# A change to a kernel

A Trainium2 kernel in raw Bass. Each change is traced through the code before it is run; then its result is given, and at the end why.

## The inputs

From the reference program:

~~~python
kernel_name = 'mk_metaformer_d1_conv_nchw384_r2_16ce35'
~~~

The reference program's inputs, by name, type and shape:

~~~text
x: float32 [16, 192, 32, 32]
L0_conv_temperature: float32 [8, 1, 1]
L0_conv_qkv_w: float32 [576, 192]
L0_conv_qkv_b: float32 [576]
L0_conv_proj_w: float32 [192, 192]
L0_conv_proj_b: float32 [192]
L0_ffn_gate_w: float32 [192, 4]
L0_ffn_gate_b: float32 [4]
L0_ffn_w1: float32 [4, 192, 768]
L0_ffn_b1: float32 [4, 768]
L0_ffn_w2: float32 [4, 768, 192]
L0_ffn_b2: float32 [4, 192]
~~~

## The kernel

This version passes the check below. Parts that the changes do not touch are left out, as marked.

~~~python
from contextlib import ExitStack
import concourse.bass as bass
from concourse import mybir
F32 = mybir.dt.float32
F16 = mybir.dt.float16
I32 = mybir.dt.int32
ALU = mybir.AluOpType
ACT = mybir.ActivationFunctionType
AX = mybir.AxisListType
B, C, NTOK = 16, 192, 1024
NH, HD = 8, 24
P = 128
HC = C // 2
NT = NTOK // P
HALF = 512
QKV = 3 * C
QCOLS = QKV // 2
NE, HID = 4, 4 * C
# ... lines 19 to 24 left out
PAIRS = [(a, b) for a in range(NE) for b in range(a + 1, NE)]
NPAIR = len(PAIRS)
SLOT = 4
TROWS = SLOT * P
CAP = B * NTOK
NTILE = (B * NTOK + NPAIR * (TROWS - 1)) // TROWS
ID, GATE, MEAN, RSTD, ROW = C, C + 1, C + 3, C + 4, C + 8
# ... lines 32 to 48 left out
LN1_EPS, LN2_EPS, NORM_EPS = 1e-6, 1e-5, 1e-12
MAGIC = 1597463007.0
PRODUCTS = [(0, 0, P), (1, 1, P), (2, 2, P), (0, 3, P), (1, 4, P)]
class Steps:
    def __init__(self, eng, sem, base=0):
        self.eng, self.sem, self.base, self.n = eng, sem, base, 0
    def mark(self, ins):
        ins.then_inc(self.sem, 1)
        self.n += 1
        return self.n
    def wait(self, n):
        self.eng.wait_ge(self.sem, self.base + n)
    def now(self, ins):
        self.wait(self.mark(ins))
# ... lines 63 to 71 left out
def mean_and_var(eng, steps, stats, mean, var, t, eps, done=None):
    steps.mark(eng.tensor_tensor(mean, stats[:, :, 1], stats[:, :, 4], ALU.add))
    steps.mark(eng.tensor_tensor(t, stats[:, :, 1], stats[:, :, 4], ALU.subtract))
    steps.now(eng.tensor_tensor(var, stats[:, :, 2], stats[:, :, 5], ALU.add))
    steps.mark(eng.tensor_scalar(mean, mean, 0.5, 0.0, ALU.mult, ALU.add))
    steps.mark(eng.tensor_scalar(t, t, 0.5, 0.0, ALU.mult, ALU.add))
    steps.now(eng.tensor_scalar(var, var, 1.0 / C, eps, ALU.mult, ALU.add))
    steps.now(eng.tensor_tensor(t, t, t, ALU.mult))
    last = eng.tensor_tensor(var, var, t, ALU.add)
    if done is None:
        steps.now(last)
    else:
        last.then_inc(done, 1)
class Mlp:
    def __init__(self, nc, ctx):
        def sb(name, shape, dt=F32):
            return ctx.enter_context(nc.sbuf_tensor(name, shape, dt))
        self.ident = sb("ident", [P, P])
        self.ident16 = sb("ident16", [P, P], F16)
        self.table = sb("table", [P, 3, NTILE], I32)
# ... lines 92 to 95 left out
        self.rows = nc.dram_tensor("sorted_rows", [NPAIR * CAP, ROW], F32, kind="Internal").ap()
        self.pack = nc.dram_tensor("expert_pack", [NE, P, PACK], F32, kind="Internal").ap()
        self.y_tokens = nc.dram_tensor("y_tokens", [B * NTOK + TROWS, C], F32, kind="Internal").ap()
    def stage(self, nc, ctx):
        def sb(name, shape, dt=F32):
            return ctx.enter_context(nc.sbuf_tensor(name, shape, dt))
# ... lines 102 to 115 left out
        self.x_tok = tokens[:, 2 * NTOK:].rearrange("p (t c) -> p t c", t=NT)
# ... lines 117 to 120 left out
    def load_small(self, dma, proj_b, gate_w, gate_b):
# ... lines 122 to 127 left out
        dma(self.bias_g[:, :], gate_b.rearrange("(a e) -> a e", a=1).to_broadcast([P, NE])).then_inc(self.s_bl, 16)
    def pack_biases(self, dma, b1, b2):
        for e in range(NE):
# ... lines 131 to 134 left out
            dma(self.pack[e, :, BIAS2:PACK], b2[e:e + 1, :].to_broadcast([P, C])).then_inc(self.s_pack, 16)
# ... lines 136 to 141 left out
    def load_expert(self, sp, e, w1, w2):
        for s, (lo, hi, at) in enumerate(((0, P, 0), (P, C, 0), (64, C, 0))):
            sp.dma_start(self.stage1[at:at + hi - lo, s, :], w1[e, lo:hi, :]).then_inc(self.s_load, 16)
        sp.dma_start(self.stage1[64:P, 1, :], w1[e, 0:64, :]).then_inc(self.s_load, 16)
        sp.dma_start(self.stage2[:, :, :], w2[e].rearrange("(k p) c -> p k c", p=P)).then_inc(self.s_load, 16)
    def split_piece(self, dve, e, i):
# ... lines 148 to 160 left out
                       (b[:, :, :], w2[:, e, 0, :, :], w2[:, e, 1, :, :]))[i - 2]
        dve.scalar_tensor_tensor(lo, src, WSCALE, hi, ALU.mult, ALU.subtract).then_inc(self.s_split, 1)
def post_order():
    out = []
# ... lines 165 to 184 stand in the diff
            jobs[u].append(("u", r))
            jobs[u + 1].append(("v", r))
        if r >= 2:
            jobs[u + 1].append(("q", r - 2))
# ... lines 189 to 211 stand in the diff
    if isinstance(img, int) and img == -1:
        return kind in "qkn"
    if isinstance(img, int) and img == B:
        return kind == "b"
    return kind in "qn"
# ... lines 217 to 225 stand in the diff
    def sem(name):
        return ctx.enter_context(nc.semaphore(name))
    x_img = x.rearrange("b (k c) h w -> b c k (h w)", k=2)
    mlp.stage(nc, ctx)
    ident, ident16 = mlp.ident, mlp.ident16
    ones = sb("ones", [P, P])
# ... lines 232 to 235 left out
    bias_proj = sb("bias_proj", [P, C])
# ... lines 237 to 241 left out
    x_in, x_tok = mlp.x_in, mlp.x_tok
    x_res = sb("x_res", [P, 2, NT, C])
    stats = sb("stats", [P, NT, 6])
    mean = sb("mean", [P, NT])
    var = sb("var", [P, NT])
    rstd = sb("rstd", [P, NT])
# ... lines 248 to 255 left out
    minus_half = sb("minus_half", [P, 2 * NH])
# ... lines 257 to 263 left out
    rows = sb("rows", [P, NT, ROW])
    rows_x1, rows_mean, rows_rstd, rows_id = rows[:, :, 0:C], rows[:, :, MEAN], rows[:, :, RSTD], rows[:, :, ID]
# ... lines 266 to 271 left out
    dots = sb("dots", [P, NT, NE])
    stats2 = sb("stats2", [P, NT, 6])
    var2 = sb("var2", [P, NT])
    tmp2 = sb("tmp2", [P, NT])
    logits = sb("logits", [P, NT, NE])
    top = sb("top", [P, NT])
    expo = sb("expo", [P, NT, NE])
    lower = sb("lower", [P, NE, NE])
    beats = sb("beats", [P, NT, NE, NE])
    ties = sb("ties", [P, NT, NE, NE])
    rank = sb("rank", [P, NT, NE])
    unmask = sb("unmask", [P, NT, NE])
    total = sb("total", [P, NT])
    part = sb("part", [P, NT])
    gates = sb("gates", [P, NT, NE])
    pick = sb("pick", [P, NT, 2])
    member = sb("member", [P, NPAIR, NT])
    carry = sb("carry", [P, NPAIR, NT])
    upto = sb("upto", [P, NPAIR, NT])
    counts = sb("counts", [P, 2 * NPAIR], F16)
    pair_base = sb("pair_base", [P, NPAIR])
    place = sb("place", [P, NPAIR])
    spot = sb("spot", [P, NT, NPAIR])
    index_f = sb("index_f", [P, NT])
    index = sb("index", [P, NT], I32)
# ... lines 297 to 299 left out
    pair_cols = sb("pair_cols", [P, 2, NPAIR])
    held = sb("held", [P, NPAIR])
    ntile = sb("ntile", [P, NPAIR])
    ntile_i = sb("ntile_i", [P, NPAIR], I32)
    tile_end = sb("tile_end", [P, NPAIR])
    tile_beg = sb("tile_beg", [P, NPAIR])
    last_row = sb("last_row", [P, NPAIR])
    flat = sb("probs", [P, PRING * NTOK])
    probs = flat[:, :].rearrange("p (r n) -> p r n", r=PRING)
    tile_d, tile_in, tile_v = (flat[:, i * NTOK:i * NTOK + NTILE * NPAIR].rearrange("p (i c) -> p i c", c=NPAIR) for i in range(3))
    tile_row, tile_a, tile_b = (flat[:, (3 + i) * NTOK:(3 + i) * NTOK + NTILE] for i in range(3))
# ... lines 311 to 315 left out
    ps_m = ctx.enter_context(nc.psum_tensor("ps_m", [P, 2, HALF], F32))
# ... lines 317 to 322 left out
    s_scatter = sem("s_scatter")
    s_carry = sem("s_carry")
# ... lines 325 to 331 left out
    s_x = sem("s_x")
    with nc.Block() as block:
        @block.sync
        def _(sp):
# ... lines 336 to 341 left out
            sp.dma_start(bias_qkv[:, :], qkv_b.rearrange("(a n) -> a n", a=1).to_broadcast([P, QKV])).then_inc(s_bload, 16)
            sp.dma_start(bias_proj[:, :], proj_b.rearrange("(a n) -> a n", a=1).to_broadcast([P, C])).then_inc(s_bload, 16)
            sp.dma_start(temps[:, :], temp.rearrange("h a b -> (a b) h").to_broadcast([P, NH])).then_inc(s_bload, 16)
            sp.wait_ge(s_fill, 4)
            for c in range(NPAIR):
                sp.dma_start(mlp.rows[c * CAP:c * CAP + TROWS, :].rearrange("(p s) w -> p s w", s=SLOT),
                             rows[:, 0:SLOT, :]).then_inc(s_filled, 16)
# ... lines 349 to 359 left out
        def _(pool):
# ... lines 361 to 383 left out
            pool.memset(counts[:, :], 0.0).then_inc(s_carry, 1)
# ... lines 385 to 391 left out
            pool.wait_ge(s_filled, 16 * NPAIR)
            fill.now(pool.tensor_copy(rows_id, iota_i[:, :]))
            pool.dma_start(mlp.y_tokens[B * NTOK:B * NTOK + P, :], rows[:, 0, 0:C]).then_inc(s_scatter, 16 * NT)
        @block.tensor
        def _(pe):
# ... lines 397 to 399 left out
            for s, lo in ((0, 0), (1, P), (2, 64)):
                for j in range(WJ):
                    if n >= 2:
                        pe.wait_ge(s_wt_free, n - 1)
                    pe.transpose(ps_m[:, n % 2, 0:HC], w_src[:, j, lo:lo + P], ident[0:HC, 0:HC]).then_inc(s_wt, 1)
# ... lines 405 to 420 left out
        def _(dve):
# ... lines 422 to 439 left out
            for s in range(3):
                for j in range(WJ):
                    dve.wait_ge(s_wt, n + 1)
                    at = j * HC + (NE if j * HC >= QKV else 0)
# ... lines 444 to 452 left out
            dve.tensor_tensor(bias_gx[:, :, :], mlp.half_g[:, :, :],
                              mlp.half_b[:, :].unsqueeze(2).to_broadcast([HC, 2, NE]), ALU.mult).then_inc(s_wgc, 1)
# ... lines 455 to 467 left out
    s_job_done = sem("s_job_done")
# ... lines 469 to 475 left out
    s_pre = sem("s_pre")
    s_var = sem("s_var")
    s_rstd = sem("s_rstd")
    s_res = sem("s_res")
# ... lines 480 to 485 stand in the diff
    s_logit = sem("s_logit")
    s_exp = sem("s_exp")
    s_count = sem("s_count")
    s_rows = sem("s_rows")
    s_index = sem("s_index")
    s_table = sem("s_table")
    def wait_taken(eng, img, job):
        n = job if isinstance(job, int) else jobs_of(img).index(job)
        if n < 0:
            img, n = img - 1, n + len(jobs_of(img - 1))
        scalar = on_scalar(img, jobs_of(img)[n][0])
        eng.wait_ge(s_job_act if scalar else s_job_done,
                    jobs_before(img, scalar) + count(img, jobs_of(img)[:n + 1], scalar))
    def job_bank(img, n):
        if isinstance(img, int) and img == B and n % 6 >= 2:
            return ps_s[:, (n % 6 - 2) // 2, n % 2, :]
        return ps_m[:, n % 2, :]
    def sp_image(sp, img):
        if not isinstance(img, int) or img + 2 < B:
            sp.wait_ge(s_job, jobs_before(img) + jobs_of(img).index(("x", NT - 1)) + 1)
            nxt = img + 2 if isinstance(img, int) else (img + 2) % B
            sp.dma_start(x_in[:, :, :], x_img[nxt]).then_inc(s_x, 16)
        if isinstance(img, int) and img == B - 1:
# ... lines 509 to 515 stand in the diff
                mlp.load_expert(sp, e, mlp_args[2], mlp_args[4])
                if e:
                    mlp.store_expert(sp, e - 1)
            mlp.store_expert(sp, NE - 1)
    def scores(pe, img, par, u):
        g, m, j = u // (UNITS // 2), u % (UNITS // 2) // GH, u % GH
        h = g * GH + j
        if u == 0:
            pe.wait_ge(s_ones, 4)
            last = jobs_of(img - 1)
            for kind in "qk":
                wait_taken(pe, img, last.index((kind, NT - 1)) - len(last))
# ... lines 528 to 543 left out
        mm.then_inc(s_pv, 1)
    def products(pe, out, rows_t, cols):
        for i, (c, w, rows) in enumerate(PRODUCTS):
            mm = pe.matmul(out, rows_t[0:rows, c, :], w_all[0:rows, w, cols], start=(i == 0), stop=(i == 4))
        return mm
    def pe_job(pe, img, par, n, job):
        kind, t = job
        bank = job_bank(img, n)
        if isinstance(img, int) and img == B and n == 2:
            pe.wait_ge(s_probs, UNITS * B)
        elif isinstance(img, int) and img == B and n > 2:
            if n >= 6:
                wait_taken(pe, img, n - 6)
        elif not (isinstance(img, int) and img == -1 and n < 2):
            wait_taken(pe, img, n - 2)
        tile = slice(t * P, (t + 1) * P)
# ... lines 560 to 570 left out
        elif kind in "uv":
# ... lines 572 to 576 left out
        elif kind in "qk":
# ... lines 578 to 584 left out
        elif kind == "a":
            if t == 0:
                pe.wait_ge(s_o, 4 * img)
            for g in range(2):
                mm = pe.transpose(bank[:, g * P:(g + 1) * P], o_sb[:, 1 - par, g, tile], ident[:, :])
        elif kind == "b":
            pe.wait_ge(s_o_lo, NT * (img - 1) + t + 1)
            b16 = bank.bitcast(F16)
# ... lines 593 to 599 stand in the diff
            pe.wait_ge(s_carry, B + 1)
            mm = pe.matmul(bank[:, 0:NPAIR], ones16[:, :], counts[:, NPAIR:2 * NPAIR], start=True, stop=True)
        else:
# ... lines 603 to 605 left out
    def pe_image(pe, img, par, attend=True):
        n = 0
        for u in range(UNITS):
            if attend:
                scores(pe, img, par, u)
            if u in PV_AT and u >= PV_LAG and attend:
                pv(pe, img, par, (u - PV_LAG) // 2)
            elif u in PV_AT and u < PV_LAG and has_post(img):
                pv(pe, img - 1, 1 - par, PVS + (u - PV_LAG) // 2)
            for job in jobs_at(img, u):
                pe_job(pe, img, par, n, job)
                n += 1
    def act_image(act, img, par, attend=True):
        n = 0
        for u in range(UNITS):
            if attend:
                act.wait_ge(s_scores, UNITS * img + u + 1)
                if not (isinstance(img, int) and UNITS * img + u < PRING):
# ... lines 624 to 632 stand in the diff
                    act.wait_ge(s_job, jobs_before(img) + n + 1)
                if scalar and kind in "nb":
                    act.activation((xn_t if kind == "n" else o_t)[:, t % 2, :, :].rearrange("p k n -> p (k n)"),
                                   bank.bitcast(F16)[:, 0:3 * P], ACT.Copy).then_inc(s_job_act, 1)
                elif scalar:
                    act.activation(stacks[1 - par][0:KROWS, "qk".index(kind), :, t * P:(t + 1) * P],
                                   bank.bitcast(F16)[0:KROWS, :].rearrange("p (h n) -> p h n", h=NH),
                                   ACT.Copy).then_inc(s_job_act, 1)
                n += 1
# ... lines 642 to 648 stand in the diff
        dve.wait_ge(s_job, jobs_before(img) + n + 1)
        if not (isinstance(img, int) and img == -1 and n == 0):
# ... lines 651 to 658 stand in the diff
            dve.scalar_tensor_tensor(qk[:, t, :, :].rearrange("p h d -> p (h d)")[:, 0:QCOLS], bank[:, 0:QCOLS],
                                     1.0 / WSCALE, bias_qkv[:, 0:QCOLS], ALU.mult, ALU.add).then_inc(s_job_done, 1)
        elif kind == "v":
            dve.tensor_scalar(gx[:, t, :], bank[:, QCOLS:QCOLS + NE], 1.0 / WSCALE, None, ALU.mult)
# ... lines 663 to 667 left out
        elif kind in "qk":
            dve.tensor_copy(stacks[nxt][0:KROWS, "qk".index(kind), :, t * P:(t + 1) * P],
                            bank.bitcast(F16)[0:KROWS, :].rearrange("p (h n) -> p h n", h=NH)).then_inc(s_job_done, 1)
# ... lines 671 to 680 left out
            dve.tensor_tensor(hi.rearrange("p (h d) -> p h d", d=HD), o[:, :, 0:HD], rec,
                              ALU.mult).then_inc(s_job_done, 1)
        elif kind == "b":
# ... lines 684 to 790 stand in the diff
    def split_rows(dve, img, t, pre):
        if t == 0:
            dve.wait_ge(s_rstd, img + 2)
# ... lines 794 to 800 left out
        dve.tensor_tensor(xn_split[:, t % 2, C:2 * C], xn[:, :], xn_split[:, t % 2, 0:C],
                          ALU.subtract).then_inc(s_xn, 1)
    def head_norms(dve, img, t, pre):
# ... lines 804 to 807 left out
        dve.tensor_reduce(sumsq[:, t, :], qk_sq[:, :, :], AX.X, ALU.add).then_inc(s_sumsq, 1)
    def split_heads(dve, img, t, pre, part):
# ... lines 810 to 817 left out
        elif part == 1:
            if t >= QRING:
                wait_taken(dve, img, ("k", t - QRING))
            pre.mark(dve.tensor_copy(qs[:, :, 0:4:2, :], q2))
            pre.now(dve.tensor_copy(ks[:, :, 0:2, :], k2))
# ... lines 823 to 841 stand in the diff
            for kind, t in jobs_at(img, u):
                if kind == "a":
                    wait_taken(pool, img, ("a", t))
                    pool.tensor_tensor(o_split[:, t % 2, C:2 * C], o_norm[:, t % 2, :], o_split[:, t % 2, 0:C],
                                       ALU.subtract).then_inc(s_o_lo, 1)
            if has_pre(img) and u - 1 in ROUNDS[:NT]:
# ... lines 848 to 865 stand in the diff
        for u in range(UNITS):
            if u in TAKE_AT and has_post(img):
                take_o(dve, img - 1, 1 - par, 1, TAKE_AT.index(u))
            if u - UNITS // 2 in TAKE_AT and attend:
# ... lines 870 to 876 stand in the diff
                    dve.wait_ge(s_probs, UNITS * (B - 1))
                    dve.wait_ge(s_sumsq, NT * B)
# ... lines 879 to 892 stand in the diff
                    pre.now(dve.tensor_tensor(gx_res[:, 1 - par, :, :], gx[:, :, :],
                                              const_gx[:, :].unsqueeze(1).to_broadcast([P, NT, NE]), ALU.add))
                if u == X_UNITS[-1] + 1:
# ... lines 896 to 902 left out
                if v == 1 and 0 <= r < NT:
                    head_norms(dve, img, r, pre)
                if v in (0, 2, 3) and 0 < r <= NT:
                    split_heads(dve, img, r - 1, pre, (0, 2, 3).index(v))
# ... lines 907 to 913 stand in the diff
        @block.sync
# ... lines 915 to 923 stand in the diff
        @block.tensor
# ... lines 925 to 951 stand in the diff
        @block.vector
# ... lines 953 to 961 stand in the diff
LAG = 2
HBUF, HSPLIT = 3, 4
XN_AT, CAST_AT, SUB_AT, N_AT = 3, 4, 5, 6
ACC_AT, ADD_AT, SCATTER_ROWS_AT = 9, (8, 2), 4
TILE_PRE_STEPS = 3 * SLOT + 1
# ... lines 967 to 972 left out
def expert_stage(nc, ctx, mlp):
    def sb(name, shape, dt=F32):
        return ctx.enter_context(nc.sbuf_tensor(name, shape, dt))
    def sem(name):
        return ctx.enter_context(nc.semaphore(name))
    ident16 = mlp.ident16
    packs = sb("packs", [P, 2, 2, PACK])
    rows = sb("tile_rows", [P, 2, SLOT, ROW])
# ... lines 981 to 996 left out
    s_job_done = sem("m_job_done")
# ... lines 998 to 1023 left out
    def load_rows(sp, i):
        first = sp.value_load(mlp.table[0:1, 0, i:i + 1], min_val=0, max_val=NPAIR * CAP - TROWS)
        sp.dma_start(rows[:, i % 2, :, :],
                     mlp.rows[bass.ds(first, TROWS), :].rearrange("(p s) w -> p s w", s=SLOT)).then_inc(s_row[i % 2], 16)
    def load_pack(sp, i, slot):
        e = sp.value_load(mlp.table[0:1, 1 + slot, i:i + 1], min_val=0, max_val=NE - 1)
        sp.dma_start(packs[:, i % 2, slot, :],
                     mlp.pack[bass.ds(e, 1), :, :].rearrange("a p w -> (a p) w")).then_inc(s_pack[i % 2][slot], 16)
# ... lines 1032 to 1065 left out
    def pe_tile(pe, tile, par, main=True):
# ... lines 1067 to 1094 left out
    def pool_tile(pool, tile, par, main=True):
        for n in range(STEPS):
            if has_last(tile) and n == SCATTER_ROWS_AT:
                wait_rows(pool, tile - 1)
            if main:
# ... lines 1100 to 1102 left out
                pool.tensor_tensor(h_split[:, n % HSPLIT, 1, :], h_f32[:, n % HBUF, :], h_split[:, n % HSPLIT, 0, :],
                                   ALU.subtract).then_inc(s_h, 1)
            if has_last(tile) and SCATTER_ROWS_AT <= n < SCATTER_ROWS_AT + SLOT:
                put_rows(pool, tile - 1, 1 - par, n - SCATTER_ROWS_AT)
    def add_expert(dve, tile, par, slot, own):
# ... lines 1108 to 1110 left out
        for t in range(SLOT):
            ins = dve.scalar_tensor_tensor((y_sb if slot else acc)[:, par, t, :],
# ... lines 1113 to 1118 left out
    def start_acc(dve, tile, nxt, pre):
        for slot in range(2):
            dve.wait_ge(s_pack[nxt][slot], loaded(tile + 1))
        for slot in range(2):
            for t in range(SLOT):
                ins = dve.scalar_tensor_tensor(acc[:, nxt, t, :], bias2(nxt, slot), rows[:, nxt, t, GATE + slot:GATE + slot + 1],
# ... lines 1125 to 1131 left out
    def dve_tile(dve, tile, par, main=True):
        nxt = 1 - par
        pre = Steps(dve, s_pre, TILE_PRE_STEPS * (tile + 1))
# ... lines 1135 to 1225 left out
def output_stage(nc, ctx, mlp, out):
    def sb(name, shape, dt=F32):
        return ctx.enter_context(nc.sbuf_tensor(name, shape, dt))
    def sem(name):
        return ctx.enter_context(nc.semaphore(name))
# ... lines 1231 to 1294 left out
        mlp = Mlp(nc, both)
# ... lines 1296 to 1299 left out
def kernel(**inputs):
# ... lines 1301 to 1305 left out
    for name in _INS:
        a = _np.ascontiguousarray(inputs[name])
        arrays[f"in_{name}_dram"] = a
        args.append(nc.dram_tensor(f"in_{name}_dram", a.shape, mybir.dt.from_np(a.dtype), kind="ExternalInput").ap())
    for i, (shape, dtype) in enumerate(_OUTS):
        dt = mybir.dt.from_np(_np.dtype(dtype))
        args.append(nc.dram_tensor(f"out_{i}_dram", shape, dt, kind="ExternalOutput").ap())
# ... lines 1313 to 1315 left out
~~~

## The check

Each version is built for the chip and then run in the instruction-level simulator with its race detector on. The run must end, and the outputs must be finite and agree with the reference within bounds. A version can fail by a data race, a semaphore race, a deadlock, NaN or inf, wrong values, a read of memory that it has not written, or a refusal by the build. The simulator fills memory that was never written with NaN and refuses most reads of bytes that still belong to an earlier tile.

## Change 1, to the kernel above

~~~diff
--- before.py
+++ after.py
@@ -165,20 +165,17 @@
     for r in range(NT + 2):
         out += [(k, r - lag) for lag, k in enumerate("abc") if 0 <= r - lag < NT]
     return out
-X_UNITS = tuple(range(NT))
-ROUNDS = tuple(range(13, 63, 5))
-EARLY_POST = tuple(range(6, 13))
-POST_SLOTS = [(2, 3, 4)] * 5 + [(2, 3)] + [()] * (NT - 4)
-ROUTE_AT = {"stats": 43, "rstd": 45, "logits": 47, "exp": 48, "gates": 49, "classes": 51, "rows": 53}
-PLACE_AT, TABLE_AT, GX_AT = 52, 54, 56
-SCATTER_AT = tuple(range(54, 54 + NT))
-def unit_jobs():
-    post = iter(post_order())
+X_UNITS = tuple(range(2, NT + 2))
+ROUNDS = tuple(range(14, 64, 5))
+POST_UNITS = tuple(range(16, 64, 2))
+LATE_POST_UNITS = tuple(range(20, 44))
+EARLY_ROUTE = {"stats": 1, "rstd": 2, "logits": 5, "exp": 6, "gates": 9, "classes": 12, "pairs": 14, "place": 16, "put": 18}
+LATE_ROUTE = {"stats": 45, "rstd": 46, "logits": 48, "exp": 49, "gates": 50, "classes": 52, "pairs": 53, "place": 58, "put": 60}
+TABLE_AT, GX_AT = 59, 63
+def unit_jobs(post_units):
     jobs = {u: [] for u in range(UNITS)}
     for t, u in enumerate(X_UNITS):
         jobs[u].append(("x", t))
-    for u in EARLY_POST:
-        jobs[u].append(next(post))
     jobs[ROUNDS[0] - 1].append(("n", 0))
     for r, u in enumerate(ROUNDS):
         if r < NT:
@@ -189,23 +186,34 @@
             jobs[u + 3].append(("k", r - 2))
         if r + 1 < NT:
             jobs[u + 2].append(("n", r + 1))
-        for v in POST_SLOTS[r]:
-            jobs[u + v].append(next(post))
-    jobs[PLACE_AT].append(("r", 0))
+    for job, u in zip(post_order(), post_units):
+        jobs[u].append(job)
+    jobs[EARLY_ROUTE["place"]].append(("r", 0))
+    jobs[LATE_ROUTE["place"]].append(("r", 1))
     jobs[TABLE_AT].append(("z", 0))
-    assert next(post, None) is None and jobs[ROUNDS[NT + 1] + 3][-1] == ("k", NT - 1)
     return jobs
-JOBS = unit_jobs()
+JOBS, LATE_JOBS = unit_jobs(POST_UNITS), unit_jobs(LATE_POST_UNITS)
 PRE_STEPS = 66 + NT
-POST_STEPS = 43 + NT
+POST_STEPS = 2 * NT - 1
+ROUTE_STEPS = 36
 TABLE_STEPS = 20
 def has_pre(img):
     return not isinstance(img, int) or img + 1 < B
 def has_post(img):
     return not isinstance(img, int) or img >= 1
+def routes(img):
+    out = []
+    if not isinstance(img, int) or 2 <= img < B:
+        out.append((EARLY_ROUTE, img - 1))
+    if isinstance(img, int) and img >= B - 1:
+        out.append((LATE_ROUTE, img))
+    return out
 def jobs_at(img, u):
-    last = isinstance(img, int) and img == B
-    return [(k, t) for k, t in JOBS.get(u, []) if (last if k == "z" else has_post(img) if k in "abcr" else has_pre(img))]
+    late = isinstance(img, int) and img >= B - 1
+    early = not isinstance(img, int) or 2 <= img < B
+    runs = {"a": has_post(img), "b": has_post(img), "c": has_post(img), "z": isinstance(img, int) and img == B}
+    return [(k, t) for k, t in (LATE_JOBS if late else JOBS)[u]
+            if ((early, late)[t] if k == "r" else runs.get(k, has_pre(img)))]
 def jobs_of(img):
     return [j for u in range(UNITS) for j in jobs_at(img, u)]
 def on_scalar(img, kind):
@@ -217,9 +225,9 @@
 def count(img, jobs, scalar=None):
     return sum(scalar is None or on_scalar(img, k) == scalar for k, _ in jobs)
 def jobs_before(img, scalar=None):
-    if isinstance(img, int) and img <= 1 or isinstance(img, int) and img == B:
+    if isinstance(img, int):
         return sum(count(i, jobs_of(i), scalar) for i in range(-1, img))
-    return jobs_before(1, scalar) + count(2, jobs_of(2), scalar) * (img - 1)
+    return jobs_before(3, scalar) + count(3, jobs_of(3), scalar) * (img - 3)
 def attention_phase(nc, ctx, mlp, mlp_args, x, temp, qkv_w, qkv_b, proj_w, proj_b, x1_tokens):
     def sb(name, shape, dt=F32):
         return ctx.enter_context(nc.sbuf_tensor(name, shape, dt))
@@ -480,6 +488,7 @@
     s_sumsq = sem("s_sumsq")
     s_inv = sem("s_inv")
     s_post = sem("s_post")
+    s_route = sem("s_route")
     s_o_lo = sem("s_o_lo")
     s_var2 = sem("s_var2")
     s_rstd2 = sem("s_rstd2")
@@ -509,7 +518,7 @@
             sp.wait_ge(s_job, jobs_before(B - 1))
             sp.wait_ge(s_x, 16 * (B + 1))
             sp.wait_ge(s_xn, NT * B)
-            sp.wait_ge(s_res, B)
+            sp.wait_ge(s_res, NT // 2 * B)
             for e in range(NE):
                 if e:
                     sp.wait_ge(mlp.s_split, WPIECES * e)
@@ -593,7 +602,7 @@
             for k in range(3):
                 mm = pe.transpose(b16[:, k * P:(k + 1) * P], o_split[:, t % 2, k * P:(k + 1) * P], ident16[:, :])
         elif kind == "r":
-            pe.wait_ge(s_count, img)
+            pe.wait_ge(s_count, routes(img)[-1 if t else 0][1])
             pe.matmul(bank[:, 0:NPAIR], before16[:, :], counts[:, 0:NPAIR], start=True, stop=False)
             mm = pe.matmul(bank[:, 0:NPAIR], ones16[:, :], counts[:, NPAIR:2 * NPAIR], start=False, stop=True)
         elif kind == "z":
@@ -624,9 +633,10 @@
                     act.wait_ge(s_pv, PVS * img + 2 * ((u - PRING) // GH) + 2)
                 act.activation(probs[:, u % PRING, :], ps_s[:, u % 2, :, :].rearrange("p f n -> p (f n)"),
                                ACT.Exp).then_inc(s_probs, 1)
-            if has_post(img) and u == ROUTE_AT["exp"]:
-                act.wait_ge(s_logit, img)
-                act.activation(expo[:, :, :], logits[:, :, :], ACT.Exp).then_inc(s_exp, 1)
+            for at, number in routes(img):
+                if u == at["exp"]:
+                    act.wait_ge(s_logit, number)
+                    act.activation(expo[:, :, :], logits[:, :, :], ACT.Exp).then_inc(s_exp, 1)
             for kind, t in jobs_at(img, u):
                 scalar, bank = on_scalar(img, kind), job_bank(img, n)
                 if scalar:
@@ -642,7 +652,7 @@
     def take_o(dve, img, par, g, f):
         dve.wait_ge(s_pv, PVS * img + PVS // 2 * (g + 1) - 1 + f)
         dve.tensor_copy(o_sb[:, par, g, f * HALF:(f + 1) * HALF], ps_o[:, f, :]).then_inc(s_o, 1)
-    def dve_job(dve, img, par, n, job, pre, post):
+    def dve_job(dve, img, par, n, job, pre, post, route):
         kind, t = job
         done = jobs_before(img, False) + count(img, jobs_of(img)[:n], False)
         bank = job_bank(img, n)
@@ -651,8 +661,8 @@
             dve.wait_ge(s_job_done, done)
         nxt = 1 - par
         if kind == "x":
-            if t == 0 and not (isinstance(img, int) and img == -1):
-                dve.wait_ge(s_res, img + 1)
+            if t % 2 == 0 and not (isinstance(img, int) and img == -1):
+                dve.wait_ge(s_res, NT // 2 * img + t // 2 + 1)
             dve.bn_stats(stats[:, t, :], bank[:, 0:C])
             dve.tensor_copy(x_tok[:, t, :], bank[:, 0:C]).then_inc(s_job_done, 1)
         elif kind == "u":
@@ -684,107 +694,106 @@
             dve.tensor_copy(o_t[:, t % 2, :, :].rearrange("p k n -> p (k n)"),
                             bank.bitcast(F16)[:, 0:3 * P]).then_inc(s_job_done, 1)
         elif kind == "r":
-            post.now(dve.tensor_tensor(place[:, :], bank[:, 0:NPAIR], pair_base[:, :], ALU.add))
+            route.now(dve.tensor_tensor(place[:, :], bank[:, 0:NPAIR], pair_base[:, :], ALU.add))
             dve.tensor_tensor(counts[:, NPAIR:2 * NPAIR], counts[:, NPAIR:2 * NPAIR], counts[:, 0:NPAIR],
                               ALU.add).then_inc(s_carry, 1)
             by_pair = lambda v: v[:, :, :].rearrange("p c t -> p t c")
-            post.now(dve.tensor_tensor(spot[:, :, :], by_pair(upto), place[:, :].unsqueeze(1).to_broadcast([P, NT, NPAIR]),
+            route.now(dve.tensor_tensor(spot[:, :, :], by_pair(upto), place[:, :].unsqueeze(1).to_broadcast([P, NT, NPAIR]),
                                        ALU.add))
-            post.now(dve.tensor_tensor(spot[:, :, :], spot[:, :, :], by_pair(member), ALU.mult))
+            route.now(dve.tensor_tensor(spot[:, :, :], spot[:, :, :], by_pair(member), ALU.mult))
             dve.tensor_reduce(index_f[:, :], spot[:, :, :], AX.X, ALU.add).then_inc(s_job_done, 1)
             dve.wait_ge(s_job_done, done + 1)
-            if not (isinstance(img, int) and img == 1):
-                dve.wait_ge(s_scatter, 16 * NT * img)
+            dve.wait_ge(s_scatter, 16 * NT * routes(img)[-1 if t else 0][1])
             dve.tensor_copy(index[:, :], index_f[:, :]).then_inc(s_index, 1)
         elif kind == "z":
-            tile_table(dve, bank, post)
+            tile_table(dve, bank, route)
         else:
             if t == 0:
                 dve.wait_ge(s_scatter, 16 * NT * img)
                 if not has_pre(img):
-                    dve.wait_ge(s_res, img)
+                    dve.wait_ge(s_res, NT // 2 * img)
             scale = 1.0 / (WSCALE * OSCALE)
             dve.scalar_tensor_tensor(dots[:, t, :], bank[:, C:C + NE], scale, gx_res[:, nxt, t, :], ALU.mult, ALU.add)
             dve.scalar_tensor_tensor(rows_x1[:, t, :], bank[:, 0:C], scale, x_res[:, nxt, t, :],
                                      ALU.mult, ALU.add).then_inc(s_job_done, 1)
             if t >= 1:
                 post.mark(dve.bn_stats(stats2[:, t - 1, :], rows_x1[:, t - 1, :]))
-    def row_stats(dve, img, post):
-        wait_taken(dve, img, ("c", NT - 1))
-        post.now(dve.bn_stats(stats2[:, NT - 1, :], rows_x1[:, NT - 1, :]))
-        mean_and_var(dve, post, stats2, rows_mean, var2[:, :], tmp2[:, :], LN2_EPS, s_var2)
-    def row_logits(dve, img, post):
+    def row_stats(dve, number, route):
+        dve.wait_ge(s_post, POST_STEPS * number)
+        route.now(dve.bn_stats(stats2[:, NT - 1, :], rows_x1[:, NT - 1, :]))
+        mean_and_var(dve, route, stats2, rows_mean, var2[:, :], tmp2[:, :], LN2_EPS, s_var2)
+    def row_logits(dve, number, route):
         bc = lambda v: v.unsqueeze(2).to_broadcast([P, NT, NE])
-        dve.wait_ge(s_rstd2, img)
-        post.now(dve.tensor_tensor(logits[:, :, :], dots[:, :, :], bc(rows_rstd), ALU.mult))
-        post.now(dve.tensor_tensor(logits[:, :, :], logits[:, :, :],
+        dve.wait_ge(s_rstd2, number)
+        route.now(dve.tensor_tensor(logits[:, :, :], dots[:, :, :], bc(rows_rstd), ALU.mult))
+        route.now(dve.tensor_tensor(logits[:, :, :], logits[:, :, :],
                                    mlp.bias_g[:, :].unsqueeze(1).to_broadcast([P, NT, NE]), ALU.add))
-        post.now(dve.tensor_reduce(top[:, :], logits[:, :, :], AX.X, ALU.max))
+        route.now(dve.tensor_reduce(top[:, :], logits[:, :, :], AX.X, ALU.max))
         dve.tensor_tensor(logits[:, :, :], logits[:, :, :], bc(top[:, :]), ALU.subtract).then_inc(s_logit, 1)
-    def row_gates(dve, img, post):
-        dve.wait_ge(s_exp, img)
+    def row_gates(dve, number, route):
+        dve.wait_ge(s_exp, number)
         p_i = expo[:, :, :].unsqueeze(3).to_broadcast([P, NT, NE, NE])
         p_j = expo[:, :, :].unsqueeze(2).to_broadcast([P, NT, NE, NE])
-        post.mark(dve.tensor_reduce(total[:, :], expo[:, :, :], AX.X, ALU.add))
-        post.mark(dve.tensor_tensor(beats[:, :, :, :], p_j, p_i, ALU.is_gt))
-        post.now(dve.tensor_tensor(ties[:, :, :, :], p_j, p_i, ALU.is_equal))
-        post.now(dve.tensor_tensor(ties[:, :, :, :], ties[:, :, :, :],
+        route.mark(dve.tensor_reduce(total[:, :], expo[:, :, :], AX.X, ALU.add))
+        route.mark(dve.tensor_tensor(beats[:, :, :, :], p_j, p_i, ALU.is_gt))
+        route.now(dve.tensor_tensor(ties[:, :, :, :], p_j, p_i, ALU.is_equal))
+        route.now(dve.tensor_tensor(ties[:, :, :, :], ties[:, :, :, :],
                                    lower[:, :, :].unsqueeze(1).to_broadcast([P, NT, NE, NE]), ALU.mult))
-        post.now(dve.tensor_tensor(beats[:, :, :, :], beats[:, :, :, :], ties[:, :, :, :], ALU.add))
-        post.now(dve.tensor_reduce(rank[:, :, :], beats[:, :, :, :], AX.X, ALU.add))
-        post.mark(dve.tensor_scalar(unmask[:, :, :], rank[:, :, :], 2.0, None, ALU.is_ge))
-        post.now(dve.tensor_scalar(rank[:, :, :], rank[:, :, :], 2.0, None, ALU.is_lt))
-        post.now(dve.tensor_tensor(gates[:, :, :], expo[:, :, :], rank[:, :, :], ALU.mult))
-        post.now(dve.tensor_reduce(part[:, :], gates[:, :, :], AX.X, ALU.add))
-        post.now(dve.scalar_tensor_tensor(part[:, :], total[:, :], 1e-9, part[:, :], ALU.mult, ALU.add))
-        post.now(dve.reciprocal(part[:, :], part[:, :]))
-        post.now(dve.tensor_tensor(gates[:, :, :], gates[:, :, :], part[:, :].unsqueeze(2).to_broadcast([P, NT, NE]),
+        route.now(dve.tensor_tensor(beats[:, :, :, :], beats[:, :, :, :], ties[:, :, :, :], ALU.add))
+        route.now(dve.tensor_reduce(rank[:, :, :], beats[:, :, :, :], AX.X, ALU.add))
+        route.mark(dve.tensor_scalar(unmask[:, :, :], rank[:, :, :], 2.0, None, ALU.is_ge))
+        route.now(dve.tensor_scalar(rank[:, :, :], rank[:, :, :], 2.0, None, ALU.is_lt))
+        route.now(dve.tensor_tensor(gates[:, :, :], expo[:, :, :], rank[:, :, :], ALU.mult))
+        route.now(dve.tensor_reduce(part[:, :], gates[:, :, :], AX.X, ALU.add))
+        route.now(dve.scalar_tensor_tensor(part[:, :], total[:, :], 1e-9, part[:, :], ALU.mult, ALU.add))
+        route.now(dve.reciprocal(part[:, :], part[:, :]))
+        route.now(dve.tensor_tensor(gates[:, :, :], gates[:, :, :], part[:, :].unsqueeze(2).to_broadcast([P, NT, NE]),
                                    ALU.mult))
-    def row_classes(dve, img, post):
+    def row_classes(dve, number, route):
         chosen = rank[:, :, :].rearrange("p t e -> p e t")
         c = 0
         for a in range(NE - 1):
             n = NE - 1 - a
-            post.mark(dve.tensor_tensor(member[:, c:c + n, :], chosen[:, a:a + 1, :].to_broadcast([P, n, NT]),
+            route.mark(dve.tensor_tensor(member[:, c:c + n, :], chosen[:, a:a + 1, :].to_broadcast([P, n, NT]),
                                         chosen[:, a + 1:NE, :], ALU.mult))
             c += n
-        post.wait(post.n)
-        post.now(dve.tensor_tensor_scan(upto[:, :, :].rearrange("p c t -> p (c t)"),
+        route.wait(route.n)
+        route.now(dve.tensor_tensor_scan(upto[:, :, :].rearrange("p c t -> p (c t)"),
                                         carry[:, :, :].rearrange("p c t -> p (c t)"),
                                         member[:, :, :].rearrange("p c t -> p (c t)"), 0.0, ALU.mult, ALU.add))
-        dve.wait_ge(s_carry, img)
+        dve.wait_ge(s_carry, number)
         dve.tensor_copy(counts[:, 0:NPAIR], upto[:, :, NT - 1]).then_inc(s_count, 1)
-    def row_pairs(dve, img, post):
-        post.mark(dve.tensor_tensor(pick[:, :, 0:1], gates[:, :, 2:3], unmask[:, :, 1:2], ALU.mult))
-        post.now(dve.tensor_tensor(pick[:, :, 1:2], gates[:, :, 1:2], unmask[:, :, 2:3], ALU.mult))
-        post.now(dve.tensor_tensor(pick[:, :, :], pick[:, :, :], gates[:, :, 1:3], ALU.add))
-        post.now(dve.tensor_tensor(pick[:, :, :], pick[:, :, :], unmask[:, :, 0:4:3], ALU.mult))
-        post.mark(dve.tensor_tensor(rows[:, :, GATE:GATE + 2], pick[:, :, :], gates[:, :, 0:4:3], ALU.add))
+    def row_pairs(dve, number, route):
+        route.mark(dve.tensor_tensor(pick[:, :, 0:1], gates[:, :, 2:3], unmask[:, :, 1:2], ALU.mult))
+        route.now(dve.tensor_tensor(pick[:, :, 1:2], gates[:, :, 1:2], unmask[:, :, 2:3], ALU.mult))
+        route.now(dve.tensor_tensor(pick[:, :, :], pick[:, :, :], gates[:, :, 1:3], ALU.add))
+        route.now(dve.tensor_tensor(pick[:, :, :], pick[:, :, :], unmask[:, :, 0:4:3], ALU.mult))
+        route.mark(dve.tensor_tensor(rows[:, :, GATE:GATE + 2], pick[:, :, :], gates[:, :, 0:4:3], ALU.add))
         dve.tensor_scalar(rows_id, rows_id, 1.0 * NTOK, None, ALU.add).then_inc(s_rows, 1)
-    def tile_table(dve, bank, post):
+    def tile_table(dve, bank, route):
         by_tile = lambda v: v.unsqueeze(1).to_broadcast([P, NTILE, NPAIR])
         number = iota_t[:, :].unsqueeze(2).to_broadcast([P, NTILE, NPAIR])
         dve.tensor_copy(held[:, :], bank[:, 0:NPAIR]).then_inc(s_job_done, 1)
         dve.wait_ge(s_job_done, jobs_before(B, False) + count(B, jobs_of(B), False))
-        post.mark(dve.tensor_scalar(last_row[:, :], held[:, :], -1.0 * TROWS, None, ALU.add))
-        post.now(dve.tensor_scalar(ntile[:, :], held[:, :], TROWS - 1.0, None, ALU.add))
-        post.now(dve.tensor_copy(ntile_i[:, :], ntile[:, :]))
-        post.now(dve.tensor_scalar(ntile_i[:, :], ntile_i[:, :], TROWS.bit_length() - 1, None, ALU.logical_shift_right))
-        post.now(dve.tensor_copy(ntile[:, :], ntile_i[:, :]))
-        post.now(dve.tensor_tensor_scan(tile_end[:, :], ones[:, 0:NPAIR], ntile[:, :], 0.0, ALU.mult, ALU.add))
-        post.now(dve.tensor_tensor(tile_beg[:, :], tile_end[:, :], ntile[:, :], ALU.subtract))
-        post.mark(dve.tensor_tensor(tile_in, number, by_tile(tile_end[:, :]), ALU.is_lt))
-        post.now(dve.tensor_tensor(tile_d, number, by_tile(tile_beg[:, :]), ALU.subtract))
-        post.now(dve.scalar_tensor_tensor(tile_in, tile_d, 0.0, tile_in, ALU.is_ge, ALU.mult))
-        post.now(dve.scalar_tensor_tensor(tile_d, tile_d, 1.0 * TROWS, by_tile(last_row[:, :]), ALU.mult, ALU.min))
-        post.now(dve.tensor_scalar(tile_d, tile_d, 0.0, 1.0, ALU.max, ALU.add))
-        post.now(dve.tensor_tensor(tile_d, tile_d, by_tile(pair_base[:, :]), ALU.add))
-        post.now(dve.tensor_tensor(tile_d, tile_d, tile_in, ALU.mult))
-        post.now(dve.tensor_reduce(tile_row, tile_d, AX.X, ALU.add))
+        route.mark(dve.tensor_scalar(last_row[:, :], held[:, :], -1.0 * TROWS, None, ALU.add))
+        route.now(dve.tensor_scalar(ntile[:, :], held[:, :], TROWS - 1.0, None, ALU.add))
+        route.now(dve.tensor_copy(ntile_i[:, :], ntile[:, :]))
+        route.now(dve.tensor_scalar(ntile_i[:, :], ntile_i[:, :], TROWS.bit_length() - 1, None, ALU.logical_shift_right))
+        route.now(dve.tensor_copy(ntile[:, :], ntile_i[:, :]))
+        route.now(dve.tensor_tensor_scan(tile_end[:, :], ones[:, 0:NPAIR], ntile[:, :], 0.0, ALU.mult, ALU.add))
+        route.now(dve.tensor_tensor(tile_beg[:, :], tile_end[:, :], ntile[:, :], ALU.subtract))
+        route.mark(dve.tensor_tensor(tile_in, number, by_tile(tile_end[:, :]), ALU.is_lt))
+        route.now(dve.tensor_tensor(tile_d, number, by_tile(tile_beg[:, :]), ALU.subtract))
+        route.now(dve.scalar_tensor_tensor(tile_in, tile_d, 0.0, tile_in, ALU.is_ge, ALU.mult))
+        route.now(dve.scalar_tensor_tensor(tile_d, tile_d, 1.0 * TROWS, by_tile(last_row[:, :]), ALU.mult, ALU.min))
+        route.now(dve.tensor_scalar(tile_d, tile_d, 0.0, 1.0, ALU.max, ALU.add))
+        route.now(dve.tensor_tensor(tile_d, tile_d, by_tile(pair_base[:, :]), ALU.add))
+        route.now(dve.tensor_tensor(tile_d, tile_d, tile_in, ALU.mult))
+        route.now(dve.tensor_reduce(tile_row, tile_d, AX.X, ALU.add))
         for i, v in enumerate((tile_a, tile_b)):
-            post.now(dve.tensor_tensor(tile_v, tile_in, by_tile(pair_cols[:, i, :]), ALU.mult))
-            post.now(dve.tensor_reduce(v, tile_v, AX.X, ALU.add))
-        post.now(dve.tensor_scalar(tile_b, tile_b, 1.0, None, ALU.add))
+            route.now(dve.tensor_tensor(tile_v, tile_in, by_tile(pair_cols[:, i, :]), ALU.mult))
+            route.now(dve.tensor_reduce(v, tile_v, AX.X, ALU.add))
+        route.now(dve.tensor_scalar(tile_b, tile_b, 1.0, None, ALU.add))
         for i, v in enumerate((tile_row, tile_a, tile_b)):
             dve.tensor_copy(mlp.table[:, i, :], v).then_inc(s_table, 1)
         dve.wait_ge(s_table, 3)
@@ -823,19 +832,29 @@
             pre.mark(dve.tensor_tensor(qs[:, :, 1:4:2, :], q2, qs[:, :, 0:4:2, :], ALU.subtract))
         else:
             dve.tensor_tensor(ks[:, :, 2:4, :], k2, ks[:, :, 0:2, :], ALU.subtract).then_inc(s_qk, 1)
+    def keep_input(pool, img, par, i):
+        wait_taken(pool, img, ("c", 2 * i + 1) if has_post(img) else ("x", 2 * i + 1))
+        tiles = slice(2 * i, 2 * i + 2)
+        pool.tensor_tensor(x_res[:, 1 - par, tiles, :], x_tok[:, tiles, :],
+                           bias_proj[:, :].unsqueeze(1).to_broadcast([P, 2, C]), ALU.add).then_inc(s_res, 1)
     def pool_image(pool, img, par):
         for u in range(UNITS):
-            if has_post(img) and u == ROUTE_AT["rstd"]:
-                pool.wait_ge(s_var2, img)
-                pool.tensor_tensor(rows_rstd, var2[:, :], minus_half[:, 0:NT], ALU.pow).then_inc(s_rstd2, 1)
-            if has_post(img) and u in SCATTER_AT:
-                t = SCATTER_AT.index(u)
-                if t == 0:
-                    pool.wait_ge(s_rows, img)
-                    pool.wait_ge(s_index, img)
+            for at, number in routes(img):
+                if u == at["rstd"]:
+                    pool.wait_ge(s_var2, number)
+                    pool.tensor_tensor(rows_rstd, var2[:, :], minus_half[:, 0:NT], ALU.pow).then_inc(s_rstd2, 1)
+                if u == at["put"]:
+                    pool.wait_ge(s_rows, number)
+                    pool.wait_ge(s_index, number)
                     pool.tensor_tensor(scatter_ok[:, :], var2[:, 0:1], var2[:, 0:1], ALU.add)
-                pool.indirect_dma_start(mlp.rows[:, :], bass.IndirectOffsetOnAxis(ap=index[:, t:t + 1], axis=0),
-                                        rows[:, t, :], None).then_inc(s_scatter, 16)
+                if 0 <= u - at["put"] < NT // 2:
+                    for t in range(2 * (u - at["put"]), 2 * (u - at["put"]) + 2):
+                        pool.indirect_dma_start(mlp.rows[:, :], bass.IndirectOffsetOnAxis(ap=index[:, t:t + 1], axis=0),
+                                                rows[:, t, :], None).then_inc(s_scatter, 16)
+            if has_pre(img) and has_post(img):
+                for i in range(NT // 2 - 1):
+                    if ("c", 2 * i + 1) in jobs_at(img, u - 1 if u else 0):
+                        keep_input(pool, img, par, i)
             if has_pre(img) and u == X_UNITS[-1] + 1:
                 pool.wait_ge(s_var, img + 2)
                 pool.tensor_tensor(rstd[:, :], var[:, :], minus_half[:, 0:NT], ALU.pow).then_inc(s_rstd, 1)
@@ -848,18 +867,14 @@
                 t = ROUNDS.index(u - 1)
                 pool.wait_ge(s_sumsq, NT * (img + 1) + t + 1)
                 pool.tensor_tensor(inv_norm[:, t, :], sumsq[:, t, :], minus_half[:, :], ALU.pow).then_inc(s_inv, 1)
-        if not has_pre(img):
-            return
-        if has_post(img):
-            wait_taken(pool, img, ("c", NT - 1))
-        else:
-            wait_taken(pool, img, ("x", NT - 1))
-        pool.tensor_tensor(x_res[:, 1 - par, :, :], x_tok[:, :, :],
-                           bias_proj[:, :].unsqueeze(1).to_broadcast([P, NT, C]), ALU.add).then_inc(s_res, 1)
+        if has_pre(img):
+            for i in range(NT // 2 - 1 if has_post(img) else 0, NT // 2):
+                keep_input(pool, img, par, i)
     def dve_image(dve, img, par, attend=True):
         n = 0
         pre = Steps(dve, s_pre, PRE_STEPS * (img + 1))
         post = Steps(dve, s_post, POST_STEPS * (img - 1))
+        route = Steps(dve, s_route, ROUTE_STEPS * (routes(img)[0][1] - 1) if routes(img) else 0)
         if has_pre(img) and not (isinstance(img, int) and img == -1):
             dve.wait_ge(s_xn, NT * (img + 1))
             dve.wait_ge(s_qk, NT * (img + 1))
@@ -870,7 +885,7 @@
                 take_o(dve, img, par, 0, TAKE_AT.index(u - UNITS // 2))
             for job in jobs_at(img, u):
                 if not on_scalar(img, job[0]):
-                    dve_job(dve, img, par, n, job, pre, post)
+                    dve_job(dve, img, par, n, job, pre, post, route)
                 n += 1
             if isinstance(img, int) and img == B - 1 and WUNIT <= u and (u % WUNIT) < WPIECES and u // WUNIT <= NE:
                 if u == WUNIT:
@@ -879,14 +894,14 @@
                     dve.wait_ge(s_qk, NT * B)
                     dve.wait_ge(s_job, jobs_before(B - 1))
                 mlp.split_piece(dve, u // WUNIT - 1, u % WUNIT)
-            if has_post(img):
+            for at, number in routes(img):
                 for stage, step in (("stats", row_stats), ("logits", row_logits), ("gates", row_gates),
-                                    ("classes", row_classes), ("rows", row_pairs)):
-                    if u == ROUTE_AT[stage]:
-                        step(dve, img, post)
+                                    ("classes", row_classes), ("pairs", row_pairs)):
+                    if u == at[stage]:
+                        step(dve, number, route)
             if has_pre(img):
                 if u == GX_AT:
-                    wait_taken(dve, img, ("v", NT - 1))
+                    wait_taken(dve, img, ("c" if has_post(img) else "v", NT - 1))
                     pre.now(dve.tensor_tensor(std[:, :], var[:, :], rstd[:, :], ALU.mult))
                     pre.now(dve.tensor_tensor(gx[:, :, :], gx[:, :, :], std[:, :].unsqueeze(2).to_broadcast([P, NT, NE]),
                                               ALU.mult))
@@ -907,7 +922,9 @@
                 if v == 4 and 0 <= r and r + 2 < NT:
                     split_rows(dve, img, r + 2, pre)
         if has_post(img):
-            assert post.n == POST_STEPS + (TABLE_STEPS if isinstance(img, int) and img == B else 0), post.n
+            assert post.n == POST_STEPS, post.n
+        table = TABLE_STEPS if isinstance(img, int) and img == B else 0
+        assert route.n == ROUTE_STEPS * len(routes(img)) + table, route.n
         if has_pre(img):
             assert pre.n == PRE_STEPS, (pre.n, PRE_STEPS)
     with nc.Block() as block:
@@ -915,9 +932,11 @@
         def _(sp):
             sp_image(sp, -1)
             sp_image(sp, 0)
-            with sp.Fori(0, B // 2 - 1) as i:
+            sp_image(sp, 1)
+            sp_image(sp, 2)
+            with sp.Fori(0, B // 2 - 2) as i:
                 for k in range(2):
-                    sp_image(sp, i * 2 + 1 + k)
+                    sp_image(sp, i * 2 + 3 + k)
             sp_image(sp, B - 1)
             sp_image(sp, B)
             sp.wait_ge(mlp.s_pack, 16 * (NE * (NK + 1) + 2 * NE))
@@ -925,27 +944,33 @@
         def _(pe):
             pe_image(pe, -1, 1, attend=False)
             pe_image(pe, 0, 0)
-            with pe.Fori(0, B // 2 - 1) as i:
+            pe_image(pe, 1, 1)
+            pe_image(pe, 2, 0)
+            with pe.Fori(0, B // 2 - 2) as i:
                 for k in range(2):
-                    pe_image(pe, i * 2 + 1 + k, 1 - k)
+                    pe_image(pe, i * 2 + 3 + k, 1 - k)
             pe_image(pe, B - 1, 1)
             pe_image(pe, B, 0, attend=False)
         @block.scalar
         def _(act):
             act_image(act, -1, 1, attend=False)
             act_image(act, 0, 0)
-            with act.Fori(0, B // 2 - 1) as i:
+            act_image(act, 1, 1)
+            act_image(act, 2, 0)
+            with act.Fori(0, B // 2 - 2) as i:
                 for k in range(2):
-                    act_image(act, i * 2 + 1 + k, 1 - k)
+                    act_image(act, i * 2 + 3 + k, 1 - k)
             act_image(act, B - 1, 1)
             act_image(act, B, 0, attend=False)
         @block.gpsimd
         def _(pool):
             pool_image(pool, -1, 1)
             pool_image(pool, 0, 0)
-            with pool.Fori(0, B // 2 - 1) as i:
+            pool_image(pool, 1, 1)
+            pool_image(pool, 2, 0)
+            with pool.Fori(0, B // 2 - 2) as i:
                 for k in range(2):
-                    pool_image(pool, i * 2 + 1 + k, 1 - k)
+                    pool_image(pool, i * 2 + 3 + k, 1 - k)
             pool_image(pool, B - 1, 1)
             pool_image(pool, B, 0)
             pool.wait_ge(s_scatter, 16 * NT * (B + 1))
@@ -953,9 +978,11 @@
         def _(dve):
             dve_image(dve, -1, 1, attend=False)
             dve_image(dve, 0, 0)
-            with dve.Fori(0, B // 2 - 1) as i:
+            dve_image(dve, 1, 1)
+            dve_image(dve, 2, 0)
+            with dve.Fori(0, B // 2 - 2) as i:
                 for k in range(2):
-                    dve_image(dve, i * 2 + 1 + k, 1 - k)
+                    dve_image(dve, i * 2 + 3 + k, 1 - k)
             dve_image(dve, B - 1, 1)
             dve_image(dve, B, 0, attend=False)
 STEPS = 2 * NK
~~~

### Trace

1. Hunks in order.
 - Schedule: X_UNITS move to 2..9 and ROUNDS to 14..59. POST_UNITS become 16,18,..,62 and late ones 20..43. Two route tables replace ROUTE_AT. An assert that ("k", NT-1) is the last job is removed.
 - `jobs_at` gets r0/r1 gates.
 - `jobs_before` is extrapolated from image 3.
 - New semaphore s_route, with POST_STEPS 15 and ROUTE_STEPS 36.
 - sp: s_res counts 4 per image.
 - PE: r waits on s_count by route number.
 - ACT: Exp of logits is placed by route.
 - DVE: row_* take number and route. The r job waits s_scatter by number.
 - Pool: keep_input writes x_res in four pieces. Scatters go two per unit.
 - Loops: images 1 and 2 are peeled, leaving Fori of 6.

2. Step counts. row_stats is 1 bn_stats plus 7 counted in mean_and_var (the last op goes to s_var2), so 8. Logits 3, gates 13, classes 4, r 3, pairs 5: total 36 = ROUTE_STEPS. Old POST_STEPS 43+8 = 51 = 36+15, and 15 = 2*NT-1. Both agree.

3. Loop peel. Images 3..14 run in Fori, six trips of two, and 15 and 16 follow. At the first trip a wait on image 2 uses jobs_before(3) - count(3). Image 2 has early True, has_pre and has_post, so its list equals that of image 3 and the extrapolation is exact.

4. s_res. Image k adds 4, starting at k=-1, so image img-1 takes the total from 4*img to 4*img+4. The x job t waits `NT // 2 * img + t // 2 + 1`, exactly the piece that reads x_tok tiles t and t+1 of the pair. The last total is 4*B, as sp and image B wait for. keep_input writes x_res[:, 1-par] tiles 2i and 2i+1 after c(2i+1) is taken, and c is that half's reader. All eight x jobs precede on DVE. Closed.

5. Scatter and rows. Route number m in image m+1 puts at units 18..21. The pool's initial fill gives 16*NT. c0 of image img (post index 5, unit 26) waits 16*NT*img, meaning numbers up to img-1, before overwriting rows. The index copy waits 16*NT*number, meaning earlier scatters. rows_mean of number m is written at unit 1 of image m+1, after c0 of image m waited for number m-1. In image 15, early number 14 puts at 18, c0 is at unit 25, and late stats come at 45. Closed by the c0 wait.

6. Carry. The memset gives 1 and each r gives 1. Classes wait s_carry >= number, and z waits B+1 = 17 after sixteen r jobs. Closed.

7. Row stats now waits `s_post` at 15*number in place of c7's s_job_done. That last count comes from the bn_stats issued after c7's row write on the same DVE queue. For early routes, image img-1 at GX_AT already waited c7 through `wait_taken(dve, img, ("c" if has_post(img) else "v", NT - 1))`. Late routes rest on the later instruction's increment, and ACT, DVE and GpSimd queues are strict FIFO in the Trainium skill's PSUM page. No fault is pinned here.

8. PSUM banks of jobs. `job_bank` gives `ps_m[:, n % 2, :]`, with n restarting at 0 each image, and PE guards with `wait_taken(pe, img, n - 2)`. Question: does n-2 across an image border name the last user of the same bank? That needs an even job count, or some other order.
 Count for image 2: x, n, u, v, q, k give 8 each = 48; a, b, c give 24; r0 gives 1. The total is 73, odd. The last job has index 72 and sits in bank 0. Image 3 job 0 also takes bank 0, but waits on index -2, which is job 71 in bank 1.
 For image 1 the count is 72, since early is False, so the 1 to 2 border is right.

9. The old list was also odd (48+24+1). What covered it? At `u == 0`, `scores` waits for ("q", NT-1) and ("k", NT-1) of the previous image, and the old assert required ("k", NT-1) to be the last job. So job 72 was k7, and the u == 0 wait freed bank 0 before x0.

10. New order. For r = 9, u = 59: k7 goes to jobs[62]. Posts are appended after the rounds, and post index 23, c7, goes to POST_UNITS[23] = 16+46 = 62. So jobs[62] is k7 then c7; index 71 is k7 (bank 1) and index 72 is c7 (bank 0). The removed assert would have failed.
 The c7 readers on DVE are `dots[:, t, :], bank[:, C:C + NE]` and `rows_x1[:, t, :], bank[:, 0:C]`, whose s_job_done increment comes one after k7's. Image 3's x0 on PE waits only for job -2 = k7, one s_job_done short. Job 1 (x1) waits -1 = c7, but x0 is issued before it.

11. Does another wait order x0 behind c7's readers? In image 3, PE first runs scores for units 0, 1 and 2. Of the previous image's jobs, unit 0 waits for q7 and k7 only, both before c7. The scores of units 1 and 2 need the ps_s slots that ACT's Exp frees, and up to there in image 3 ACT waits on s_scores and s_pv, neither raised by c7's DVE reads.
 pv at units below PV_LAG finishes the previous image. The first pv of the new image reuses ps_o after DVE's take_o, but it needs the four heads' probs, so it falls after unit 2. x_in's load waits `s_job` of x7 in the image before, which PE raises. Pool's keep_input of c7 raises s_res, which DVE and sp wait on, not PE. The bodies of the x branch (560 to 570), scores (528 to 543) and PV_LAG are left out; none of the printed lines supplies the order.

12. Consequence: PE writes x0 into ps_m bank 0 while DVE may still be reading c7 there, across all partitions. The Trainium skill's PSUM page says that a TensorE write and a VectorE read on one bank and quadrant collide and must be guarded by semaphore per bank. This repeats at each border 2 to 3, 3 to 4, up to 13 to 14. In time DVE may well be done first, but nothing orders it.

13. Hang check. Pool put at 18 needs s_index from DVE unit 16 and s_rows from 14. DVE unit 5 needs Pool's unit 2, gates at 9 need ACT's unit 6, and c0 at 26 needs puts 18..21. Each wait points to an earlier unit. No cycle is seen.

14. Weighing: counters, routing and x_res hold. The fault is the unguarded bank 0 reuse at the image border, exposed by c7 becoming the odd last job. Forecast: the race detector reports PE's x0 write against DVE's c7 read in ps_m, unless a left-out wait orders them.

Verdict before the run: it fails with a data race (chance of passing: 10 in 100).

### Result

The version failed with a data race.

~~~text
PsumBankConflict: PSUM bank conflict (core 0): PE WRITE(ps_m) and the earlier DVE READ(ps_m) both use PSUM bank 6, partitions 0-31, and nothing orders them: the earlier instruction is DVE instruction #821 and engine PE is only synchronized with DVE instructions through #819.
Prior Instruction I-9800 : DVE TensorScalarPtr out=[dt.float32@rows_set+1400:[[1600, 128], [1, 192]]] in=[dt.float32@ps_m_set:[[1024, 128], [1, 192]], 0.0009765625, dt.float32@x_res_set+2880:[[3072, 128], [1, 192]]] op0=AluOpType.mult reverse0=False op1=AluOpType.add reverse1=False apply_transpose=False is_tensor_scalar_addr=False is_scalar_tensor_tensor=True is_tensor_tensor_scan=False negate_second_output=False  update:S[s_job_done]++1
Current Instruction I-3063 :  PE Matmult wait:S[s_x]>=R[PE_tmp_3060] out=[dt.float32@ps_m_set:[[1024, 128], [1, 96]]] in=[dt.float32@ident_set:[[128, 96], [1, 96]], dt.float32@tokens_set:[[3584, 96], [1, 128]]] start_tensor_calc=True stop_tensor_calc=True is_transpose=True tile_size=(128, 128) tile_position=(0, 0) 
~~~

## Trying a fix

Steps 8 to 11 found this fault. The DVE read, I-9800 (#821), writes rows at 1400 = 7*200 and reads x_res at 2880 = 1536 + 7*192, so it is image 2's c7. I-3063 is the next x0, synchronized through #819 only. PE needs the border's true bank predecessor.

~~~diff
--- before.py
+++ after.py
@@ -565,5 +565,6 @@
                 wait_taken(pe, img, n - 6)
         elif not (isinstance(img, int) and img == -1 and n < 2):
-            wait_taken(pe, img, n - 2)
+            odd = n < 2 and len(jobs_of(img - 1)) % 2 == 1
+            wait_taken(pe, img, -1 - n if odd else n - 2)
         tile = slice(t * P, (t + 1) * P)
         npre = NT * (img + 1)
~~~

After a list of 73 jobs, x0 waits for job -1 (c7, bank 0) and x1 for job -2 (k7, bank 1). Lists of 48, 72 or 74 keep n - 2, so image B still waits for q7 on ACT. DVE reaches c7 without needing the next x0, so no cycle arises. The counts do not move. The risk is a second race in left-out bodies, such as the moved x, v or scatter work, which this one hid. Chance of passing: 85 in 100.

The patched version passed the check.

The race is gone without a cycle, so the patch cures it; it was not run on a chip. x0 gives up its possible overlap with c7's reads, and the new schedule stays. At 14 to 15 the added wait repeats an order that `s_count` gives. "image 2's c7" is only likely: 2880 shows `par` 0. "Lists of 48, 72 or 74" is false: image 15 has 26 jobs, so image B waits for c7 on DVE, not q7.

## Why change 1 failed

The deciding rule is in the Trainium skill's PSUM page and the message: two engines must not touch one bank and quadrant unordered. Before the change the count was 73 too, but the assert kept k7 last in its unit, which was the last unit with a job, and `scores` at u == 0 waited for it before x0. By that page an overlap on a chip raises an error and corrupts the read; that overlap was not run.

The trace in hindsight. Steps 8 to 11 decided it and hold. The result settles the doubt of step 11, which rested on left-out lines of the x branch, `scores` and PV_LAG: none of them orders the pair. Step 7 left open a late-route wait on a later DVE instruction's increment; the patched version keeps those lines and no fault was reported there. The list of borders in step 12 holds: at 14 to 15 the first PE job is r0, which waits on `s_count`, raised by DVE after c7.

To carry over. When jobs are moved in a schedule whose banks alternate by a per-image index, take the job count's parity and check, at each image border, that the wait on job n-2 names the last reader of the same PSUM bank, or that another wait orders that reader before the write. A removed assert about the last job is a place to start.
